# A change to a kernel

A Trainium2 kernel in raw Bass. Each change is traced through the code before it is run; then its result is given, and at the end why.

## The inputs

From the reference program:

~~~python
kernel_name = 'mk_vit_tower_d2_tok_img768_r4_a18938'
~~~

The reference program's inputs, by name, type and shape:

~~~text
x: float32 [64, 96, 96, 3]
L0_tok_gamma: float32 [3840]
L0_tok_beta: float32 [3840]
L0_tok_W: float32 [3840, 192]
L0_tok_b: float32 [192]
L0_attn_W_qkv: float32 [12, 16, 48]
L0_attn_b_qkv: float32 [12, 48]
L0_attn_W_out: float32 [192, 192]
L0_attn_b_out: float32 [192]
L0_ffn_qkv_w: float32 [192, 2304]
L0_ffn_qkv_b: float32 [2304]
L0_ffn_q_norm_w: float32 [64]
L0_ffn_q_norm_b: float32 [64]
L0_ffn_k_norm_w: float32 [64]
L0_ffn_k_norm_b: float32 [64]
L0_ffn_wg_w: float32 [192, 10]
L0_ffn_wg0_w: float32 [192, 2]
L0_ffn_wg1_w: float32 [192, 2]
L0_ffn_proj_w: float32 [768, 192]
L0_ffn_proj_b: float32 [192]
L1_attn_w_qkv: float32 [2304, 192]
L1_attn_w_out: float32 [192, 768]
L1_attn_b_out: float32 [192]
L1_attn_scale: float32 [12]
L1_ffn_w1: float32 [12, 192]
L1_ffn_w2: float32 [3072, 12]
L1_ffn_w_mfc: float32 [3072, 192]
L1_ffn_w_proj: float32 [192, 3072]
~~~

## The kernel

This version passes the check below. Parts that the changes do not touch are left out, as marked.

~~~python
from contextlib import ExitStack
import numpy as np
import concourse.bass as bass
from concourse import mybir
F32 = mybir.dt.float32
F32R = mybir.dt.float32r
BF16 = mybir.dt.bfloat16
U32 = mybir.dt.uint32
ALU = mybir.AluOpType
ACT = mybir.ActivationFunctionType
AX = mybir.AxisListType
IMAGES, SIDE, CHANNELS, PATCH = 64, 96, 3, 16
DIM, HEADS = 192, 12
PER_SIDE = SIDE // PATCH
TOKENS = PER_SIDE * PER_SIDE
GROUP_IMAGES = 3
GT = GROUP_IMAGES * TOKENS
CHUNK_IMAGES = 18
CHUNKS = 4
CHUNK_GROUPS = CHUNK_IMAGES // GROUP_IMAGES
GROUPS_LAID = CHUNKS * CHUNK_GROUPS
GROUPS = 22
IMAGES_LAID = GROUPS_LAID * GROUP_IMAGES
WIN = PATCH + 2
ROW = (SIDE + 2) * CHANNELS
WROW = WIN * CHANNELS
WSIZE = WIN * WROW
KT = WIN // 2
SHIFTS = 5
FEATS = PATCH * PATCH * CHANNELS * SHIFTS
LO = 64
HID = 3072
HT = HID // 128
TOPK = 768
GATES = 14
MASKED = -1.0e30
def build(nc, ins, out):
    with ExitStack() as ctx:
        build_in(nc, ins, out, ctx)
def build_in(nc, ins, out, ctx):
    def sem(name):
        return ctx.enter_context(nc.semaphore(name))
# ... lines 43 to 45 left out
        def __init__(self, at):
            self.at = (at + 31) // 32 * 32
        def __call__(self, name, shape, dtype=F32):
            size = int(np.prod(shape[1:])) * (2 if dtype == BF16 else 4)
            t = nc.alloc_sbuf_tensor_at(name, shape, dtype, offset=self.at)
            self.at = (self.at + size + 31) // 32 * 32
            assert self.at <= top, (name, self.at, top)
            return t
# ... lines 54 to 71 left out
    QC = 2304 + GATES
    QD = 2304
# ... lines 74 to 80 left out
    bank = [ctx.enter_context(nc.psum_tensor(f"bank{i}", [128, 512], F32)) for i in range(8)]
# ... lines 82 to 85 left out
    def phase_end(eng, name):
        eng.drain().then_inc(done[name], 1)
        eng.wait_ge(done[name], block_engines)
# ... lines 89 to 92 left out
    B = Attention("B", shared, weights=wB, qk_bias=qk_bias, v_bias=v_bias, wout=oB, bias=out_bias[0:1, 0, :],
                  **common)
    C = Attention("C", shared, weights=splitC, wout=oC, bias=out_bias[0:1, 1, :], qk_affine=qk_affine, **common)
    D = Attention("D", shared, weights=splitD, wout=oD, bias=out_bias[0:1, 2, :], head_scale=head_scale, **common)
    F = FeedForward(nc, sem, Plan(region), bank, h, ident, ones, loaded, top)
# ... lines 98 to 145 left out
        B.scalar(act, beside=prep.scalar)
# ... lines 147 to 165 left out
        B.vector(dve, beside=prep.vector)
# ... lines 167 to 177 left out
    def _(pool):
        pA.gpsimd(pool)
        phase_end(pool, "A")
        prep.gpsimd(pool)
        phase_end(pool, "B")
        C.gpsimd(pool)
        phase_end(pool, "C")
        D.gpsimd(pool)
        phase_end(pool, "D")
        F.gpsimd_norm(pool)
        phase_end(pool, "E1")
        phase_end(pool, "E2")
def phase_tokenizer(nc, ctx, sem, plan, bank, h, ident, ones, loaded, weights_at):
# ... lines 191 to 205 left out
    p.ones_set = sem("A_ones_set")
    s_sum, s_mean, s_sq, s_var, s_log, s_rstd = (sem("A_" + n) for n in ("sum", "mean", "sq", "var", "log", "rstd"))
    s_xn, s_T, s_Tev, s_out, s_h = (sem("A_" + n) for n in ("xn", "T", "Tev", "out", "h"))
    s_w, s_bias, s_bias_sb = sem("A_w"), sem("A_bias"), sem("A_bias_sb")
# ... lines 210 to 213 left out
    def window(x, w):
        return x[:, :].rearrange("p (r c) -> p r c", c=ROW)[:, :, PATCH * CHANNELS * w:PATCH * CHANNELS * w + WROW]
    def as_window(t):
        return t[:, :].rearrange("p (r c) -> p r c", c=WROW)
# ... lines 218 to 230 left out
    def vector(dve):
        TOKW = 16 * (3 + SHIFTS)
# ... lines 233 to 248 left out
        def variances(c):
            for w in range(PER_SIDE):
                n = c * PER_SIDE + w
                dve.wait_ge(s_sq, n + 1)
                if n:
                    dve.wait_ge(s_var, n)
                dve.scalar_tensor_tensor(out=as_window(squares[1]), in0=as_window(squares[0]), scalar=1.0,
                                         in1=as_window(count), op0=ALU.mult, op1=ALU.mult,
                                         accum_out=sums[:, 2, w:w + 1]).then_inc(s_var, 1)
        def evacuate(c):
            for j in range(CHUNK_GROUPS):
                n = c * CHUNK_GROUPS + j
                dve.wait_ge(s_out, n + 1)
                dve.tensor_tensor(h[:, n, :], obank[n % 2][0:GT, 0:DIM], bias_bc[:, :], ALU.add).then_inc(s_h, 1)
# ... lines 263 to 282 left out
    def scalar(act):
        for c in range(CHUNKS):
            act.wait_ge(s_mean, c + 1)
            for w in range(PER_SIDE):
                n = c * PER_SIDE + w
                if n:
                    act.wait_ge(s_var, n)
                act.activation(as_window(squares[0]), window(xraw[c % 2], w), ACT.Square,
                               bias=sums[:, 1, w:w + 1]).then_inc(s_sq, 1)
            act.wait_ge(s_var, PER_SIDE * (c + 1))
            act.activation(sums[:, 3, :], sums[:, 2, :], ACT.Ln, bias=1e-3, scale=1.0 / FEATS).then_inc(s_log, 1)
            act.wait_ge(s_log, c + 1)
            if c:
                act.wait_ge(s_xn, PER_SIDE * c)
            act.activation(sums[:, 4, :], sums[:, 3, :], ACT.Exp, scale=-0.5).then_inc(s_rstd, 1)
            for w in range(PER_SIDE):
                for q in range(3):
                    n = (c * PER_SIDE + w) * 3 + q
                    act.wait_ge(s_T, n + 1)
                    if c:
                        act.wait_ge(s_out, CHUNK_GROUPS * c)
                    act.copy(xT[:, 3 * q:3 * q + 3, :, w],
                             tbank[n % 4][0:GT, 0:3 * GT].rearrange("p (t n) -> p t n", t=3)).then_inc(s_Tev, 1)
    def gpsimd(pool):
        for c in range(CHUNKS):
            pool.wait_ge(s_rstd, c + 1)
            for w in range(PER_SIDE):
                n = c * PER_SIDE + w
                if n >= 3:
                    pool.wait_ge(s_T, 3 * (n - 2))
                pool.tensor_scalar(as_window(xn[n % 3]), window(xraw[c % 2], w), sums[:, 1, w:w + 1],
                                   sums[:, 4, w:w + 1], ALU.add, ALU.mult).then_inc(s_xn, 1)
# ... lines 315 to 350 left out
def weight_prep(nc, sem, plan, loaded, splitC, splitD):
# ... lines 352 to 354 left out
    QC = splitC[0].shape[1]
    QD = splitD[0].shape[1]
# ... lines 357 to 362 left out
    def load(sp, ins):
        sp.wait_ge(s_zero, 1)
        sp.dma_start(raw0[:, :], ins["wC"][0:128, :]).then_inc(loaded["rawC"], 16)
        sp.dma_start(raw1[0:LO, :], ins["wC"][128:192, :]).then_inc(loaded["rawC"], 16)
        sp.dma_start(raw1[LO:128, :], ins["wC"][128:192, :]).then_inc(loaded["rawC"], 16)
        sp.dma_start(rawb[64:65, :], ins["wC"][192:193, :]).then_inc(loaded["rawC"], 16)
        sp.dma_start(rawb[96:97, :], ins["wC"][192:193, :]).then_inc(loaded["rawC"], 16)
        sp.wait_ge(s_lo, 3)
        sp.dma_start(raw0[:, 0:QD], ins["wD"][0:128, :]).then_inc(loaded["rawD"], 16)
        sp.dma_start(raw1[0:LO, 0:QD], ins["wD"][128:192, :]).then_inc(loaded["rawD"], 16)
        sp.dma_start(raw1[LO:128, 0:QD], ins["wD"][128:192, :]).then_inc(loaded["rawD"], 16)
# ... lines 374 to 388 left out
    def scalar(act, g):
        if g == 5:
            act.wait_ge(s_centred, 1)
            act.copy(splitC[0][:, :], raw0[:, :]).then_inc(s_hi, 1)
        if g == 7:
            act.wait_ge(s_centred, 2)
            act.copy(splitC[2][:, :], raw1[:, :]).then_inc(s_hi, 1)
        if g == 8:
            act.wait_ge(s_centred, 3)
            act.wait_ge(s_zero2, 1)
            act.copy(splitC[3][64:65, :], rawb[64:65, :]).then_inc(s_hi, 1)
        if g == 9:
            act.copy(splitC[3][96:97, :], rawb[96:97, :]).then_inc(s_hi, 1)
        if g == 15:
            act.wait_ge(loaded["rawD"], 48)
            act.copy(splitD[0][:, :], raw0[:, 0:QD]).then_inc(s_hi, 1)
        if g == 16:
            act.copy(splitD[2][:, :], raw1[:, 0:QD]).then_inc(s_hi, 1)
# ... lines 407 to 429 left out
def nth(g, per, k):
    return g * per + k + 1
def after(eng, s, count):
    if count > 0:
        eng.wait_ge(s, count)
def attention_buffers(plan, limit):
# ... lines 436 to 446 left out
    b.xh = [plan(f"t_xh{s}", [128, 2, GT], F32R) for s in two]
    b.xl = [plan(f"t_xl{s}", [128, GT], F32R) for s in two]
    b.xe = [plan(f"t_xe{s}", [97, GT], F32R) for s in two]
    b.raw = [plan(f"t_raw{s}", [GT, 1536]) for s in two]
    b.v = [plan(f"t_v{s}", [GT, 768 + GATES]) for s in range(3)]
    b.sq = plan("t_sq", [GT, 1536])
    b.ss = [plan(f"t_ss{s}", [GT, 128]) for s in two]
    b.lg = [plan(f"t_lg{s}", [GT, 128]) for s in two]
# ... lines 455 to 459 left out
    b.nmax = plan("t_nmax", [GT, HEADS])
    b.rsum = plan("t_rsum", [GT, HEADS])
    b.rinv = plan("t_rinv", [GT, HEADS])
    b.gate = [plan(f"t_gate{s}", [GT, HEADS]) for s in two]
    b.g = [plan(f"t_g{s}", [GT, 16]) for s in two]
    b.g10 = [plan(f"t_g10{s}", [GT, 16]) for s in two]
    b.top = [plan(f"t_top{s}", [GT, 8]) for s in two]
    b.pick = [plan(f"t_pick{s}", [GT, 8]) for s in two]
    b.gone = [plan(f"t_gone{s}", [GT, 16]) for s in two]
    b.gs = [plan(f"t_gs{s}", [GT, 16]) for s in two]
    assert plan.at <= limit, (plan.at, limit)
    return b
class Attention:
    gate_ops = 19
    def __init__(self, kind, buf, weights, wout, bias, nc, sem, bank, h, ident, ones, owner, other,
                 qk_affine=None, head_scale=None, qk_bias=None, v_bias=None):
        self.kind, self.b, self.w, self.wout, self.bias = kind, buf, weights, wout, bias
        self.h, self.ident, self.ones, self.owner, self.other = h, ident, ones, owner, other
        self.qk_affine, self.head_scale, self.qk_bias, self.v_bias = qk_affine, head_scale, qk_bias, v_bias
        self.qbank, self.sbank, self.tbank = bank[0:2], bank[2:4], bank[4:6]
        self.pv = bank[6:8]
        small = kind == "B"
        self.rows = 32 if small else 64
        self.per_tile = 128 // self.rows
        self.tiles = HEADS // self.per_tile
        self.qk_uses = 2 if small else 4
        self.turns = [("x", 0, 0), ("x", 1, 0)] + [("qk", 0, u) for u in range(self.qk_uses)]
        for g in range(GROUPS + 1):
            self.turns += [("p", g - 1, c) for c in range(3)] if g else []
            self.turns += [("x", g + 2, 0)] if g + 2 < GROUPS else []
            self.turns += [("qk", g + 1, u) for u in range(self.qk_uses)] if g + 1 < GROUPS else []
        self.vd = 32 if small else 64
        self.q_per = 1 if small else 6
        self.pv_split = [3] if small else [4, 2]
        names = ("stats mv log rstd xf T Tev xh xl Q Qev sq ss norm qn S max exp rinv rg pn PV PVev "
                 "O h gate_d gate_a init").split()
        absent = {"B": "xh xl sq ss norm qn rg gate_d gate_a", "C": "", "D": "rg gate_d gate_a"}[kind].split()
        self.s = {n: sem(f"{kind}_{n}") for n in names if n not in absent}
        self.xf_ops = 1 if small else 2
        self.inits = {"B": 1, "C": 11, "D": 1}[kind]
    def turned(self, what, g, n=0):
        return self.turns.index((what, g, n)) + 1 if g >= 0 else 0
    def turn_bank(self, what, g, n=0):
        return self.tbank[self.turns.index((what, g, n)) % 2]
    def head(self, m):
        c, n = divmod(m, 3)
        return c + 4 * n if self.per_tile == 4 else c % 2 + 2 * (n + 3 * (c // 2))
    def slot(self, hd):
        return [self.head(m) for m in range(HEADS)].index(hd)
    def head_rows(self, hd):
        lo = self.rows * (hd % self.per_tile)
        return lo, lo + self.rows
    def vector(self, dve, beside=None):
        s, b, kind = self.s, self.b, self.kind
        def norm_stats(g):
            k = g % 2
            dve.bn_stats(b.stats[k][:, :], self.h[:, g, :]).then_inc(s["stats"], 1)
            after(dve, s["stats"], nth(g, 1, 0))
            dve.bn_aggr(b.mv[k][:, :], b.stats[k][:, :]).then_inc(s["mv"], 1)
        def norm_apply(g):
            k = g % 2
            x = self.h[:, g, :]
            after(dve, s["rstd"], nth(g, 1, 0))
            after(dve, s["Tev"], self.turned("x", g - 2))
            dve.tensor_scalar(b.xf[k][:, 0:DIM], x, b.mv[k][:, 0:1], b.rstd[k][:, 0:1],
                              ALU.subtract, ALU.mult).then_inc(s["xf"], 1)
            if kind != "B":
                dve.tensor_scalar(b.xf[k][:, DIM:256], x[:, 128:DIM], b.mv[k][:, 0:1], b.rstd[k][:, 0:1],
                                  ALU.subtract, ALU.mult).then_inc(s["xf"], 1)
        def split_hi(g):
            k = g % 2
            after(dve, s["Tev"], self.turned("x", g))
            after(dve, s["Q"], nth(g - 2, self.q_per, self.q_per - 1))
            dve.tensor_copy(b.xh[k][:, :, :], b.xt[k][:, :, :]).then_inc(s["xh"], 1)
            dve.tensor_copy(b.xe[k][0:LO, :], b.xt[k][0:LO, 1, :]).then_inc(s["xh"], 1)
        def squares_sum(g, m):
            k = g % 2
            after(dve, s["sq"], nth(g, 2, m))
            v = b.sq[:, 768 * m:768 * m + 768]
            if kind == "C":
                dve.tensor_reduce(b.ss[k][:, 12 * m:12 * m + 12], v.rearrange("p (a d) -> p a d", d=64),
                                  AX.X, ALU.add).then_inc(s["ss"], 1)
            else:
                dve.tensor_reduce(b.ss[k][:, 64 * m:64 * m + 64], v.rearrange("p (a d) -> p d a", d=64),
                                  AX.X, ALU.add).then_inc(s["ss"], 1)
                after(dve, s["ss"], nth(g, 4, 2 * m))
                dve.tensor_scalar(b.ss[k][:, 64 * m:64 * m + 64], b.ss[k][:, 64 * m:64 * m + 64], 1e-19, None,
                                  ALU.max).then_inc(s["ss"], 1)
        def normalise(g, m):
            k = g % 2
            v = b.raw[k][:, 768 * m:768 * m + 768].rearrange("p (a d) -> p a d", d=64)
            if kind == "C":
                after(dve, s["norm"], nth(g, 4, 2 * m + 1))
                r = b.rn[k][:, 12 * m:12 * m + 12].unsqueeze(2).to_broadcast([GT, 12, 64])
            else:
                after(dve, s["norm"], nth(g, 8, 4 * m + 3))
                r = b.rn[k][:, 64 * m:64 * m + 64].unsqueeze(1).to_broadcast([GT, 12, 64])
            dve.tensor_tensor(v, v, r, ALU.mult).then_inc(s["qn"], 1)
        def row_max(g, c):
            after(dve, s["S"], nth(g, 4, c))
            dve.tensor_reduce(b.nmax[:, 3 * c:3 * c + 3],
                              self.sbank[c % 2][0:GT, 0:3 * GT].rearrange("p (a n) -> p a n", n=GT),
                              AX.X, ALU.max, negate=True).then_inc(s["max"], 1)
        def weigh(g, c):
            k = g % 2
            sl = slice(3 * c, 3 * c + 3)
            first = self.head(3 * c)
            heads = slice(first, first + 2 * self.per_tile + 1, self.per_tile)
            after(dve, s["exp"], nth(g, 12, 3 * c + 2))
            dve.reciprocal(b.rinv[:, sl], b.rsum[:, sl]).then_inc(s["rinv"], 1)
            after(dve, s["rinv"], nth(g, 4, c))
            if kind == "C":
                if c == 0:
                    after(dve, s["gate_d"], nth(g, self.gate_ops, self.gate_ops - 1))
                dve.tensor_tensor(b.rinv[:, sl], b.rinv[:, sl], b.gate[k][:, heads], ALU.mult)\
                   .then_inc(s["rg"], 1)
                after(dve, s["rg"], nth(g, 4, c))
            p = b.p[k][:, sl, :]
            dve.tensor_tensor(p, p, b.rinv[:, sl].unsqueeze(2).to_broadcast([GT, 3, GT]),
                              ALU.mult).then_inc(s["pn"], 1)
        def residual(g):
            after(dve, s["O"], nth(g, 1, 0))
            x = self.h[:, g, :]
            dve.tensor_tensor(x, self.pv[1][0:GT, 256:256 + DIM], x, ALU.add).then_inc(s["h"], 1)
        def values_in(g):
            after(dve, s["Q"], nth(g, 1, 0))
            after(dve, s["PV"], nth(g - 3, 1, 0))
            dve.tensor_tensor(b.v[g % 3][:, 0:384], self.qbank[g % 2][0:GT, 0:384], self.v_bias[:, :], ALU.add)\
               .then_inc(s["Qev"], 1)
        def gates(g):
            k = g % 2
            n = [0]
            gv, gs, g10 = b.g[k], b.gs[k], b.g10[k]
            logits = b.v[g % 3][:, 768:768 + GATES]
            pair = lambda t: t.rearrange("p (a c) -> p a c", c=2)
            def step(instruction, needed=True):
                instruction.then_inc(s["gate_d"], 1)
                n[0] += 1
                if needed:
                    after(dve, s["gate_d"], nth(g, self.gate_ops, n[0] - 1))
            after(dve, s["Qev"], nth(g, self.q_per, 5))
            step(dve.tensor_reduce(gs[:, 0:1], logits[:, 0:10], AX.X, ALU.max), False)
            step(dve.tensor_reduce(gs[:, 1:3], pair(logits[:, 10:14]), AX.X, ALU.max))
            step(dve.tensor_scalar(gv[:, 0:10], logits[:, 0:10], gs[:, 0:1], None, ALU.subtract), False)
            step(dve.tensor_tensor(pair(gv[:, 10:14]), pair(logits[:, 10:14]),
                                   gs[:, 1:3].unsqueeze(2).to_broadcast([GT, 2, 2]), ALU.subtract))
            after(dve, s["gate_a"], nth(g, 1, 0))
            step(dve.tensor_reduce(gs[:, 0:1], gv[:, 0:10], AX.X, ALU.add), False)
            step(dve.tensor_reduce(gs[:, 1:3], pair(gv[:, 10:14]), AX.X, ALU.add))
            step(dve.reciprocal(gs[:, 3:6], gs[:, 0:3]))
            step(dve.tensor_scalar(g10[:, 0:10], gv[:, 0:10], gs[:, 3:4], None, ALU.mult), False)
            step(dve.tensor_tensor(pair(gv[:, 10:14]), pair(gv[:, 10:14]),
                                   gs[:, 4:6].unsqueeze(2).to_broadcast([GT, 2, 2]), ALU.mult))
            step(dve.max(b.top[k][:, :], g10[:, :]))
            step(dve.tensor_copy(b.pick[k][:, 0:2], b.top[k][:, 0:2]))
            step(dve.match_replace(out=b.gone[k][:, :], in_to_replace=b.pick[k][:, :], in_values=g10[:, :],
                                   imm_value=-2.0))
            step(dve.scalar_tensor_tensor(out=gv[:, 0:10], in0=b.gone[k][:, 0:10], scalar=-2.0, in1=g10[:, 0:10],
                                          op0=ALU.is_equal, op1=ALU.mult))
            step(dve.tensor_reduce(gs[:, 6:7], gv[:, 0:10], AX.X, ALU.add))
            step(dve.tensor_scalar(gs[:, 7:8], gs[:, 6:7], float(np.finfo(np.float32).eps), None, ALU.max))
            step(dve.reciprocal(gs[:, 8:9], gs[:, 7:8]))
            step(dve.tensor_scalar(gs[:, 9:10], gs[:, 8:9], gv[:, 11:12], 4.0, ALU.mult, ALU.mult))
            step(dve.tensor_scalar(b.gate[k][:, 2:12], gv[:, 0:10], gs[:, 9:10], None, ALU.mult), False)
            step(dve.tensor_scalar(b.gate[k][:, 0:2], gv[:, 12:14], gv[:, 10:11], 4.0, ALU.mult, ALU.mult), False)
            assert n[0] == self.gate_ops
        if kind == "B":
            dve.tensor_scalar(self.qk_bias[:, 0:3], self.qk_bias[:, 0:3], float(DIM) ** -0.5, None, ALU.mult)\
               .then_inc(s["init"], 1)
        if kind == "C":
            for k in range(2):
                dve.memset(b.xe[k][64:97, :].bitcast(F32), 0.0).then_inc(s["init"], 1)
                dve.memset(b.g10[k][:, :], -1.0).then_inc(s["init"], 1)
                dve.memset(b.pick[k][:, :], -1.0).then_inc(s["init"], 1)
            dve.wait_ge(s["init"], 6)
            for k in range(2):
                dve.memset(b.xe[k][64:65, :].bitcast(F32), 1.0).then_inc(s["init"], 1)
                dve.memset(b.xe[k][96:97, :].bitcast(F32), 1.0).then_inc(s["init"], 1)
        if kind == "C":
            dve.tensor_scalar(self.qk_affine[:, 0:2], self.qk_affine[:, 0:2], 0.125, None, ALU.mult)\
               .then_inc(s["init"], 1)
        if kind == "D":
            dve.reciprocal(self.head_scale[:, 6:12], self.head_scale[:, 0:6]).then_inc(s["init"], 1)
        for n in range(3):
            if n == 2:
                norm_apply(0)
            norm_stats(n)
        norm_apply(1)
        if kind == "B":
            values_in(0)
        else:
            for n in range(2):
                split_hi(n)
            for m in range(2):
                squares_sum(0, m)
                normalise(0, m)
            if kind == "C":
                gates(0)
        for g in range(GROUPS):
            more, more2 = g + 1 < GROUPS, g + 2 < GROUPS
            if more2:
                norm_apply(g + 2)
            if kind != "B" and more:
                squares_sum(g + 1, 0)
            row_max(g, 0)
            row_max(g, 1)
            if kind != "B" and more:
                normalise(g + 1, 0)
            weigh(g, 0)
            if kind != "B" and more2:
                split_hi(g + 2)
            weigh(g, 1)
            if kind != "B" and more:
                squares_sum(g + 1, 1)
            if kind == "B" and more:
                values_in(g + 1)
            row_max(g, 2)
            row_max(g, 3)
            if kind != "B" and more:
                normalise(g + 1, 1)
            weigh(g, 2)
            weigh(g, 3)
            if g + 3 < GROUPS:
                norm_stats(g + 3)
            if g:
                residual(g - 1)
            if kind == "C" and more:
                gates(g + 1)
            if beside:
                beside(dve, g)
        residual(GROUPS - 1)
    def gpsimd(self, pool):
        s, b = self.s, self.b
        def squares(g, m):
            k = g % 2
            after(pool, s["Qev"], nth(g, self.q_per, 2 * m + 1))
            if self.kind == "C":
                after(pool, s["ss"], nth(g - 1, 2, m))
            else:
                after(pool, s["ss"], nth(g - 1, 4, 2 * m))
            if m == 0:
                after(pool, s["xl"], nth(max(g, 1), 2, 1))
            v = b.raw[k][:, 768 * m:768 * m + 768]
            pool.tensor_tensor(b.sq[:, 768 * m:768 * m + 768], v, v, ALU.mult).then_inc(s["sq"], 1)
        def split_lo(g):
            k = g % 2
            after(pool, s["xh"], nth(g, 2, 0))
            if g >= 2:
                after(pool, s["sq"], nth(g - 1, 2, 1))
            elif g == 1:
                after(pool, s["xl"], nth(0, 2, 1))
            pool.tensor_tensor(b.xl[k][:, :], b.xt[k][:, 0, :], b.xh[k][:, 0, :].bitcast(F32), ALU.subtract)\
                .then_inc(s["xl"], 1)
            after(pool, s["xl"], nth(g, 2, 0))
            pool.tensor_tensor(b.xh[k][LO:128, 1, :], b.xt[k][LO:128, 1, :], b.xh[k][LO:128, 1, :].bitcast(F32),
                               ALU.subtract).then_inc(s["xl"], 1)
        for n in range(2):
            split_lo(n)
        squares(0, 0)
        squares(0, 1)
        squares(1, 0)
        for g in range(GROUPS):
            if g + 1 < GROUPS:
                squares(g + 1, 1)
            if g + 2 < GROUPS:
                split_lo(g + 2)
                squares(g + 2, 0)
    def scalar(self, act, beside=None):
        s, b, kind = self.s, self.b, self.kind
        def norm_root(g):
            k = g % 2
            after(act, s["mv"], nth(g, 1, 0))
            act.activation(b.logv[k][:, :], b.mv[k][:, 1:2], ACT.Ln, bias=1e-5).then_inc(s["log"], 1)
            after(act, s["log"], nth(g, 1, 0))
            act.activation(b.rstd[k][:, :], b.logv[k][:, :], ACT.Exp, scale=-0.5).then_inc(s["rstd"], 1)
        def copy_x(g):
            k = g % 2
            after(act, s["T"], self.turned("x", g))
            t = self.turn_bank("x", g)
            if kind == "B":
                act.copy(b.xb[k][:, :, :], t[0:LO, 0:3 * GT].rearrange("p (a n) -> p a n", a=3)).then_inc(s["Tev"], 1)
            else:
                after(act, s["xl"], nth(g - 2, 2, 1))
                after(act, s["xh"], nth(g - 2, 2, 1))
                act.copy(b.xt[k][:, :, :], t[:, 0:2 * GT].rearrange("p (a n) -> p a n", a=2)).then_inc(s["Tev"], 1)
        def copy_chunk(g, c):
            k = g % 2
            after(act, s["Q"], nth(g, self.q_per, c))
            src = self.qbank[c % 2]
            if c < 4:
                if c == 0:
                    after(act, s["T"], self.turned("qk", g - 2, self.qk_uses - 1))
                act.copy(b.raw[k][:, 384 * c:384 * c + 384], src[0:GT, 0:384]).then_inc(s["Qev"], 1)
            else:
                if c == 4:
                    after(act, s["PV"], nth(g - 3, 2, 1))
                    if kind == "C":
                        after(act, s["gate_d"], nth(g - 3, self.gate_ops, self.gate_ops - 1))
                w = 384 + (GATES if kind == "C" and c == 5 else 0)
                act.copy(b.v[g % 3][:, 384 * (c - 4):384 * (c - 4) + w], src[0:GT, 0:w]).then_inc(s["Qev"], 1)
        def roots(g, m):
# ... lines 761 to 777 left out
        def copy_qk(g, u):
            after(act, s["T"], self.turned("qk", g, u))
            if u == 0:
                after(act, s["S"], nth(g - 1, 4, 3))
            src = self.turn_bank("qk", g, u)[:, 0:3 * GT].rearrange("p (a n) -> p a n", a=3)
            dst = b.qkT[:, 3 * u:3 * u + 3, :]
            is_q = u < self.qk_uses // 2
            if kind == "B":
                for t in range(3):
                    ins = act.activation(dst[:, t, :], src[:, t, :], ACT.Identity,
                                         scale=float(DIM) ** -0.5 if is_q else 1.0,
                                         bias=self.qk_bias[:, 3 * u + t:3 * u + t + 1])
            elif kind == "C":
                n = 0 if is_q else 2
                ins = act.activation(dst, src, ACT.Identity, scale=self.qk_affine[:, n:n + 1],
                                     bias=self.qk_affine[:, n + 1:n + 2])
            elif is_q:
                for t in range(3):
                    ins = act.activation(dst[:, t, :], src[:, t, :], ACT.Copy,
                                         scale=self.head_scale[:, 6 + 3 * u + t:6 + 3 * u + t + 1])
            else:
                ins = act.copy(dst, src)
            ins.then_inc(s["Tev"], 1)
        def exps(g, c):
            after(act, s["max"], nth(g, 4, c))
            if c == 0:
                after(act, s["T"], self.turned("p", g - 2, 2))
            for n in range(3):
                m = 3 * c + n
                act.activation(b.p[g % 2][:, m, :], self.sbank[c % 2][0:GT, n * GT:(n + 1) * GT], ACT.Exp,
                               bias=b.nmax[:, m:m + 1], accum_out=b.rsum[:, m:m + 1]).then_inc(s["exp"], 1)
        def copy_p(g, c):
            after(act, s["T"], self.turned("p", g, c))
            if c == 0:
                after(act, s["PV"], nth(g - 1, len(self.pv_split), len(self.pv_split) - 1))
            src = self.turn_bank("p", g, c)[0:GT, 0:4 * GT]
            act.copy(b.pT[:, 4 * c:4 * c + 4, :], src.rearrange("p (a n) -> p a n", a=4)).then_inc(s["Tev"], 1)
        def copy_o(g, n):
            w, t0 = self.pv_split[n], 4 * n
            after(act, s["PV"], nth(g, len(self.pv_split), n))
            if n == 0:
                after(act, s["O"], nth(g - 1, 1, 0))
            act.copy(b.oT[:, t0:t0 + w, :], self.pv[n][:, 0:w * GT].rearrange("p (a n) -> p a n", a=w))\
               .then_inc(s["PVev"], 1)
        def gate_exp(g):
            k = g % 2
            after(act, s["gate_d"], nth(g, self.gate_ops, 3))
            act.activation(b.g[k][:, 0:GATES], b.g[k][:, 0:GATES], ACT.Exp).then_inc(s["gate_a"], 1)
        act.wait_ge(s["init"], self.inits)
        for n in range(3):
            norm_root(n)
        for n in range(2):
            copy_x(n)
        if kind != "B":
            for c in range(6):
                copy_chunk(0, c)
                if c in (3, 5):
                    roots(0, (c - 3) // 2)
            copy_chunk(1, 0)
            copy_chunk(1, 1)
        if kind == "C":
            gate_exp(0)
        for g in range(GROUPS + 1):
            this, before = g < GROUPS, g > 0
            chunks = kind != "B" and g + 1 < GROUPS
            if this:
                for u in range(self.qk_uses):
                    copy_qk(g, u)
            if before:
                copy_p(g - 1, 0)
            if chunks:
                copy_chunk(g + 1, 2)
            if before:
                copy_p(g - 1, 1)
            if chunks:
                copy_chunk(g + 1, 3)
                roots(g + 1, 0)
            if this:
                exps(g, 0)
            if before:
                copy_p(g - 1, 2)
            if this:
                exps(g, 1)
            if g + 2 < GROUPS:
                copy_x(g + 2)
            if before:
                copy_o(g - 1, 0)
            if this:
                exps(g, 2)
            if chunks:
                roots(g + 1, 1)
                copy_chunk(g + 1, 4)
            if this:
                exps(g, 3)
            if before and len(self.pv_split) > 1:
                copy_o(g - 1, 1)
            if chunks:
                copy_chunk(g + 1, 5)
            if g + 3 < GROUPS:
                norm_root(g + 3)
            if kind != "B" and g + 2 < GROUPS:
                copy_chunk(g + 2, 0)
                copy_chunk(g + 2, 1)
            if kind == "C" and g + 1 < GROUPS:
                gate_exp(g + 1)
            if beside:
                beside(act, g)
    def tensor(self, pe):
        s, b, kind = self.s, self.b, self.kind
        I = self.ident
        def turn_x(g):
            k = g % 2
            t = self.turn_bank("x", g)
            after(pe, s["xf"], nth(g, self.xf_ops, self.xf_ops - 1))
            after(pe, s["Tev"], self.turned("x", g) - 2)
            w = 64 if kind == "B" else 128
            for n in range(3 if kind == "B" else 2):
                mm = pe.transpose(t[0:w, n * GT:(n + 1) * GT], b.xf[k][:, w * n:w * (n + 1)], I[0:GT, 0:GT])
            mm.then_inc(s["T"], 1)
        def project(g, c):
            k = g % 2
            dst = self.qbank[(self.q_per * g + c) % 2]
            after(pe, s["Qev"], nth(g, self.q_per, c) - 2)
            if kind == "B":
                after(pe, s["Tev"], self.turned("x", g))
                for t in range(3):
                    mm = pe.matmul(dst[0:GT, 128 * t:128 * t + 128], b.xb[k][:, t, :], self.w[:, t, 2, :],
                                   start=True, stop=True)
                mm.then_inc(s["Q"], 1)
                return
            if c == 0:
                after(pe, s["xh"], nth(g, 2, 1))
                after(pe, s["xl"], nth(g, 2, 1))
            n = 384 + (GATES if kind == "C" and c == 5 else 0)
            cols = slice(384 * c, 384 * c + n)
            o = dst[0:GT, 0:n]
            hi, lo, hi2, lo2 = self.w
            last = 97 if kind == "C" else LO
            pe.matmul(o, b.xh[k][:, 0, :], hi[:, cols], start=True, stop=False)
            pe.matmul(o, b.xh[k][:, 0, :], lo[:, cols], start=False, stop=False)
            pe.matmul(o, b.xl[k][:, :], hi[:, cols], start=False, stop=False)
            pe.matmul(o, b.xh[k][:, 1, :], hi2[:, cols], start=False, stop=False)
            pe.matmul(o, b.xe[k][0:last, :], lo2[:, cols], start=False, stop=True).then_inc(s["Q"], 1)
# ... lines 921 to 935 left out
        def scores(g, c):
            o = self.sbank[c % 2]
            after(pe, s["exp"], nth(g, 12, 3 * c - 1) - 3)
            after(pe, s["Tev"], self.turned("qk", g, self.qk_uses - 1))
            lo, hi = self.head_rows(self.head(3 * c))
            pe.matmul(o[0:GT, 0:3 * GT], self.owner[lo:lo + GROUP_IMAGES, :], self.other[lo:lo + GROUP_IMAGES, :],
                      start=True, stop=True, skip_group_check=True)
            for n in range(3):
                t = self.head(3 * c + n) // self.per_tile
                mm = pe.matmul(o[0:GT, n * GT:(n + 1) * GT], b.qkT[lo:hi, t, :], b.qkT[lo:hi, self.tiles + t, :],
                               start=False, stop=True, skip_group_check=True)
            mm.then_inc(s["S"], 1)
        def turn_p(g, c):
            t = self.turn_bank("p", g, c)
            after(pe, s["Tev"], self.turned("p", g, c) - 2)
            after(pe, s["pn"], nth(g, 4, c + 1))
            for n in range(4):
                mm = pe.transpose(t[0:GT, n * GT:(n + 1) * GT], b.p[g % 2][:, 4 * c + n, :], I[0:GT, 0:GT])
            mm.then_inc(s["T"], 1)
        def values(g, n):
            k = g % 2
            per = len(self.pv_split)
            after(pe, s["PVev"], nth(g - 1, per, n))
            if n == 1:
                after(pe, s["h"], nth(g - 1, 1, 0))
            after(pe, s["Tev"], self.turned("p", g, 2))
            after(pe, s["Qev"], nth(g, self.q_per, self.q_per - 1))
            for t in range(self.pv_split[n]):
                for j in range(self.per_tile):
                    hd = (4 * n + t) * self.per_tile + j
                    lo, hi = self.head_rows(hd)
                    mm = pe.matmul(self.pv[n][lo:hi, t * GT:(t + 1) * GT], b.v[g % 3][:, self.vd * hd:self.vd * (hd + 1)],
                                   b.pT[:, self.slot(hd), :], start=True, stop=True)
            mm.then_inc(s["PV"], 1)
        def output(g):
            after(pe, s["PVev"], nth(g, len(self.pv_split), len(self.pv_split) - 1))
            after(pe, s["h"], nth(g - 1, 1, 0))
            o = self.pv[1][0:GT, 256:256 + DIM]
            for t in range(self.tiles):
                pe.matmul(o, b.oT[:, t, :], self.wout[:, t, :], start=(t == 0), stop=False)
            pe.matmul(o, self.ones[0:1, 0:GT], self.bias, start=False, stop=True).then_inc(s["O"], 1)
        for n in range(2):
            turn_x(n)
        after(pe, s["init"], self.inits)
        for c in range(self.q_per):
            project(0, c)
        if kind != "B":
            project(1, 0)
            project(1, 1)
        for u in range(self.qk_uses):
            turn_qk(0, u)
        for g in range(GROUPS + 1):
            this, before, more = g < GROUPS, g > 0, g + 1 < GROUPS
            chunks = kind != "B" and more
            if before:
                turn_p(g - 1, 0)
            if chunks:
                project(g + 1, 2)
            if before:
                turn_p(g - 1, 1)
            if chunks:
                project(g + 1, 3)
            if this:
                scores(g, 0)
            if before:
                turn_p(g - 1, 2)
            if this:
                scores(g, 1)
            if kind == "B" and more:
                project(g + 1, 0)
            if g + 2 < GROUPS:
                turn_x(g + 2)
            if before:
                values(g - 1, 0)
            if this:
                scores(g, 2)
            if chunks:
                project(g + 1, 4)
            if this:
                scores(g, 3)
            if before and len(self.pv_split) > 1:
                values(g - 1, 1)
            if chunks:
                project(g + 1, 5)
            if before:
                output(g - 1)
            if kind != "B" and g + 2 < GROUPS:
                project(g + 2, 0)
                project(g + 2, 1)
            if more:
                for u in range(self.qk_uses):
                    turn_qk(g + 1, u)
class FeedForward:
    NT = GROUPS * GT
    NI = GROUPS * GROUP_IMAGES
    BITS = 30
    UNIT = 4
    UNITS = [UNIT] * (GROUPS // UNIT) + ([GROUPS % UNIT] if GROUPS % UNIT else [])
    def __init__(self, nc, sem, plan, bank, h, ident, ones, loaded, top):
        self.h, self.ident, self.bank, self.loaded = h, ident, bank, loaded
# ... lines 1036 to 1042 left out
        self.xh = plan("f_xh", [128, 2, self.NT], F32R)
        self.xl = plan("f_xl", [128, self.NT], F32R)
        self.pooled = plan("f_pooled", [128, 2, self.NI])
        self.wu = [plan(f"f_wu{n}", [128 if n < 3 else LO, HID], F32R) for n in range(4)]
# ... lines 1047 to 1060 left out
        self.w2 = Plan_at(plan, at)("f_w2", [12, HID])
        names = ("stats mv log rstd xf T Tev xh xl pool c1 c1s ck max nmax exp rsum rinv p init cand count step "
                 "prefix eq mask mT mTev up hid dn h whi wlo").split()
        self.s = {n: sem("F_" + n) for n in names}
    def load(self, sp, ins):
        sp.dma_start(self.w1[:, 0, :], ins["w1"][0:128, :]).then_inc(self.loaded["ffn"], 16)
        sp.dma_start(self.w1[0:LO, 1, :], ins["w1"][128:192, :]).then_inc(self.loaded["ffn"], 16)
        sp.dma_start(self.w2[:, :], ins["w2"]).then_inc(self.loaded["ffn"], 16)
        sp.dma_start(self.raw[0][:, :], ins["w_mfc"][0:128, :]).then_inc(self.loaded["rawU"], 16)
        sp.dma_start(self.raw[1][0:LO, :], ins["w_mfc"][128:192, :]).then_inc(self.loaded["rawU"], 16)
        sp.dma_start(self.raw[1][LO:128, :], ins["w_mfc"][128:192, :]).then_inc(self.loaded["rawU"], 16)
        sp.dma_start(self.wd[:, :, :], ins["w_proj"]).then_inc(self.loaded["wdn"], 16)
    def cols(self, g):
        return slice(g * GT, (g + 1) * GT)
    def vector_norm(self, dve):
        s = self.s
        def stats(g):
            k = g % 2
            dve.bn_stats(self.stats[k][:, :], self.h[:, g, :]).then_inc(s["stats"], 1)
            dve.wait_ge(s["stats"], g + 1)
            dve.bn_aggr(self.mv[k][:, :], self.stats[k][:, :]).then_inc(s["mv"], 1)
        def apply(g):
            k = g % 2
            dve.wait_ge(s["rstd"], g + 1)
            if g >= 2:
                dve.wait_ge(s["T"], g - 1)
            for n, c in enumerate((slice(0, DIM), slice(128, DIM))):
                dve.tensor_scalar(self.xf[k][:, 0:DIM] if n == 0 else self.xf[k][:, DIM:256], self.h[:, g, c],
                                  self.mv[k][:, 0:1], self.rstd[k][:, 0:1], ALU.subtract, ALU.mult)\
                   .then_inc(s["xf"], 1)
        def split(g):
            k = g % 2
            dve.wait_ge(s["Tev"], g + 1)
            dve.tensor_copy(self.xh[:, :, self.cols(g)], self.xt[k][:, :, :]).then_inc(s["xh"], 1)
            dve.tensor_reduce(self.pooled[:, :, 3 * g:3 * g + 3],
                              self.xt[k][:, :, :].rearrange("p a (m n) -> p a m n", n=TOKENS), AX.X, ALU.add)\
               .then_inc(s["pool"], 1)
# ... lines 1098 to 1106 left out
    def scalar_norm(self, act):
        s = self.s
        for g in range(GROUPS + 1):
# ... lines 1110 to 1115 left out
            if g:
                m = g - 1
                act.wait_ge(s["T"], m + 1)
                if m >= 2:
                    act.wait_ge(s["pool"], m - 1)
                    act.wait_ge(s["xl"], 2 * (m - 1))
                act.copy(self.xt[m % 2][:, :, :], self.bank[m % 2][:, 0:2 * GT].rearrange("p (a n) -> p a n", a=2))\
                   .then_inc(s["Tev"], 1)
# ... lines 1124 to 1126 left out
    def gpsimd_norm(self, pool):
        s = self.s
        for g in range(GROUPS):
            k, c = g % 2, self.cols(g)
            pool.wait_ge(s["xh"], g + 1)
            if g:
                pool.wait_ge(s["xl"], 2 * g)
            pool.tensor_tensor(self.xl[:, c], self.xt[k][:, 0, :], self.xh[:, 0, c].bitcast(F32), ALU.subtract)\
                .then_inc(s["xl"], 1)
            pool.wait_ge(s["xl"], 2 * g + 1)
            pool.tensor_tensor(self.xh[LO:128, 1, c], self.xt[k][LO:128, 1, :], self.xh[LO:128, 1, c].bitcast(F32),
                               ALU.subtract).then_inc(s["xl"], 1)
        pool.wait_ge(s["xl"], 2 * GROUPS)
        pool.wait_ge(s["whi"], 1)
        pool.tensor_tensor(self.wu[1][:, :], self.raw[0][:, :], self.wu[0][:, :].bitcast(F32), ALU.subtract)\
# ... lines 1142 to 1146 left out
    def tensor_norm(self, pe):
        s = self.s
        for g in range(GROUPS):
            k = g % 2
            pe.wait_ge(s["xf"], 2 * (g + 1))
            if g >= 2:
                pe.wait_ge(s["Tev"], g - 1)
            for a in range(2):
                mm = pe.transpose(self.bank[k][:, a * GT:(a + 1) * GT], self.xf[k][:, 128 * a:128 * (a + 1)],
                                  self.ident[0:GT, 0:GT])
            mm.then_inc(s["T"], 1)
# ... lines 1158 to 1174 left out
    def scalar_select(self, act):
        s, NI, sm = self.s, self.NI, self.small
        act.wait_ge(s["c1"], 1)
        act.activation(self.c1[:, :], self.bank[6][0:12, 0:NI], ACT.Relu, scale=1.0 / TOKENS).then_inc(s["c1s"], 1)
        act.wait_ge(s["nmax"], 1)
        for c in range(HID // 512):
            act.activation(self.p[:, 512 * c:512 * c + 512], self.bank[c][0:NI, :], ACT.Exp, bias=sm[:, 6:7],
                           accum_out=sm[:, 8 + c:9 + c]).then_inc(s["exp"], 1)
        for q in range(4):
            act.wait_ge(s["mT"], q + 1)
            act.copy(self.maskT[:, 6 * q:6 * q + 6, :],
                     self.bank[q][:, 0:6 * NI].rearrange("p (a n) -> p a n", a=6)).then_inc(s["mTev"], 1)
    def vector_select(self, dve):
        s, NI, sm, w = self.s, self.NI, self.small, self.word
        CK = HID // 512
        one_bit, prefix, cand, step = (w[:, n:n + 1] for n in range(4))
        for c in range(CK):
            dve.wait_ge(s["ck"], c + 1)
            dve.tensor_reduce(sm[:, c:c + 1], self.bank[c][0:NI, :], AX.X, ALU.max).then_inc(s["max"], 1)
        dve.wait_ge(s["max"], CK)
        dve.tensor_reduce(sm[:, 6:7], sm[:, 0:CK], AX.X, ALU.max, negate=True).then_inc(s["nmax"], 1)
        dve.memset(prefix, 0).then_inc(s["init"], 1)
        dve.memset(one_bit, 1 << (self.BITS - 1)).then_inc(s["init"], 1)
# ... lines 1198 to 1224 left out
        dve.wait_ge(s["eq"], 3)
        dve.tensor_tensor_scan(self.scan[:, :], self.eq[:, :], self.eq[:, :], 0.0, ALU.add, ALU.max)\
           .then_inc(s["eq"], 1)
        dve.wait_ge(s["eq"], 4)
# ... lines 1229 to 1233 left out
    def tiles(self):
        g0 = 0
        for u, n in enumerate(self.UNITS):
            for t in range(HT):
                yield u, g0, n, t
            g0 += n
    def tensor_mlp(self, pe):
# ... lines 1241 to 1244 left out
        def up(m):
            u, g0, n, t = order[m]
            cols, f = slice(g0 * GT, (g0 + n) * GT), slice(128 * t, 128 * (t + 1))
            if m >= 4:
                pe.wait_ge(s["hid"], m - 3)
            o = self.bank[m % 4][:, 0:n * GT]
            hi, lo, hi2, lo2 = self.wu
            pe.matmul(o, hi[:, f], self.xh[:, 0, cols], start=True, stop=False)
            pe.matmul(o, lo[:, f], self.xh[:, 0, cols], start=False, stop=False)
            pe.matmul(o, hi[:, f], self.xl[:, cols], start=False, stop=False)
            pe.matmul(o, hi2[:, f], self.xh[:, 1, cols], start=False, stop=False)
            pe.matmul(o, lo2[:, f], self.xh[0:LO, 1, cols], start=False, stop=True).then_inc(s["up"], 1)
        def down(m):
            u, g0, n, t = order[m]
            pe.wait_ge(s["hid"], m + 1)
            if t == 0 and u >= 2:
                pe.wait_ge(s["h"], sum(self.UNITS[:u - 1]))
            for j in range(n):
                o = self.bank[4 + 2 * (u % 2) + j // 2][0:GT, 256 * (j % 2):256 * (j % 2) + DIM]
                mm = pe.matmul(o, self.hid[m % 4][:, j * GT:(j + 1) * GT], self.wd[:, t, :],
                               start=(t == 0 and j % 2 == 0), stop=(t == HT - 1), skip_group_check=True)
            mm.then_inc(s["dn"], 1)
        LAG = 2
# ... lines 1268 to 1272 left out
    def vector_mlp(self, dve):
# ... lines 1274 to 1276 left out
        def finish(u, g0, n):
            dve.wait_ge(s["dn"], HT * (u + 1))
            for j in range(n):
                o = self.bank[4 + 2 * (u % 2) + j // 2][0:GT, 256 * (j % 2):256 * (j % 2) + DIM]
                dve.tensor_tensor(self.h[:, g0 + j, :], o, self.h[:, g0 + j, :], ALU.add).then_inc(s["h"], 1)
        late = None
        for m, (u, g0, n, t) in enumerate(order):
# ... lines 1284 to 1287 left out
            dve.scalar_tensor_tensor(
                out=self.hid[m % 4][:, 0:n * GT].rearrange("p (a n) -> p a n", n=TOKENS),
                in0=self.bank[m % 4][:, 0:n * GT].rearrange("p (a n) -> p a n", n=TOKENS), scalar=0.0,
                in1=self.maskT[:, t, i0:i0 + ni].unsqueeze(2).to_broadcast([128, ni, TOKENS]),
                op0=ALU.max, op1=ALU.mult).then_inc(s["hid"], 1)
            if t == 4 and late:
                finish(*late)
            if t == HT - 1:
                late = (u, g0, n)
        finish(*late)
    def scalar_mlp(self, act):
        pass
    def store(self, sp, out, stored):
        flat = out.rearrange("b n d -> (b n) d")
        total = IMAGES * TOKENS
        for g in range(GROUPS):
            rows = min(GT, total - g * GT)
            sp.wait_ge(self.s["h"], g + 1)
            sp.dma_start(flat[g * GT:g * GT + rows, :], self.h[0:rows, g, :]).then_inc(stored, 16)
        sp.wait_ge(stored, 16 * GROUPS)
def Plan_at(plan, at):
    return type(plan)(at)
def layouts(x, L0_tok_gamma, L0_tok_beta, L0_tok_W, L0_tok_b, L0_attn_W_qkv, L0_attn_b_qkv, L0_attn_W_out,
# ... lines 1311 to 1315 left out
    A = {}
# ... lines 1317 to 1323 left out
    def by_window(v):
        v = np.asarray(v).reshape(PATCH, PATCH, SHIFTS, CHANNELS, -1)
        o = np.zeros((SHIFTS, WIN, WIN, CHANNELS, v.shape[-1]), f)
        for k, (r, c) in enumerate(places):
            o[k, r:r + PATCH, c:c + PATCH] = v[:, :, k]
        return np.ascontiguousarray(o.reshape(SHIFTS, KT, GT, -1).transpose(2, 0, 1, 3))
# ... lines 1330 to 1345 left out
    A["v_bias"] = np.tile(bias[2].reshape(1, 384), (GT, 1))
# ... lines 1347 to 1357 left out
    A["qk_affine"] = np.ascontiguousarray(np.stack([np.tile(np.asarray(v), 2) for v in (
# ... lines 1359 to 1369 left out
    def quadrants(t):
        return np.tile(np.concatenate([t, np.zeros((32 - GROUP_IMAGES, t.shape[1]), t.dtype)]), (4, 1))
    A["owner"] = quadrants(np.repeat(np.eye(GROUP_IMAGES, dtype=f), TOKENS, 1))
    A["other"] = quadrants(np.tile(np.repeat((1 - np.eye(GROUP_IMAGES)) * MASKED, TOKENS, 1), (1, 3)).astype(f))
    return A
def kernel(**inputs):
    import concourse.bacc as bacc
    from concourse.bass_utils import run_bass_kernel_spmd
    arrays = layouts(**inputs)
    nc = bacc.Bacc("TRN2", target_bir_lowering=False, num_devices=1)
    ins = {name: nc.dram_tensor(f"in_{name}", a.shape, mybir.dt.from_np(a.dtype), kind="ExternalInput").ap()
           for name, a in arrays.items()}
    out = nc.dram_tensor("out_tokens", (IMAGES, TOKENS, DIM), F32, kind="ExternalOutput").ap()
    build(nc, ins, out)
    r = run_bass_kernel_spmd(nc, [{f"in_{name}": a for name, a in arrays.items()}], core_ids=[0])
    return r.results[0]["out_tokens"]
~~~

## The check

Each version is built for the chip and then run in the instruction-level simulator with its race detector on. The run must end, and the outputs must be finite and agree with the reference within bounds. A version can fail by a data race, a semaphore race, a deadlock, NaN or inf, wrong values, a read of memory that it has not written, or a refusal by the build. The simulator fills memory that was never written with NaN and refuses most reads of bytes that still belong to an earlier tile.

## Change 1, to the kernel above

~~~diff
--- before.py
+++ after.py
@@ -485,8 +485,8 @@
         self.qk_uses = 2 if small else 4
         self.turns = [("x", 0, 0), ("x", 1, 0)] + [("qk", 0, u) for u in range(self.qk_uses)]
         for g in range(GROUPS + 1):
+            self.turns += [("x", g + 2, 0)] if g + 2 < GROUPS else []
             self.turns += [("p", g - 1, c) for c in range(3)] if g else []
-            self.turns += [("x", g + 2, 0)] if g + 2 < GROUPS else []
             self.turns += [("qk", g + 1, u) for u in range(self.qk_uses)] if g + 1 < GROUPS else []
         self.vd = 32 if small else 64
         self.q_per = 1 if small else 6
@@ -655,19 +655,21 @@
                 normalise(0, m)
             if kind == "C":
                 gates(0)
+        norm_stats(3)
+        norm_apply(2)
         for g in range(GROUPS):
+            if g + 4 < GROUPS:
+                norm_stats(g + 4)
             more, more2 = g + 1 < GROUPS, g + 2 < GROUPS
-            if more2:
-                norm_apply(g + 2)
             if kind != "B" and more:
                 squares_sum(g + 1, 0)
             row_max(g, 0)
+            if kind != "B" and more2:
+                split_hi(g + 2)
             row_max(g, 1)
             if kind != "B" and more:
                 normalise(g + 1, 0)
             weigh(g, 0)
-            if kind != "B" and more2:
-                split_hi(g + 2)
             weigh(g, 1)
             if kind != "B" and more:
                 squares_sum(g + 1, 1)
@@ -680,7 +682,7 @@
             weigh(g, 2)
             weigh(g, 3)
             if g + 3 < GROUPS:
-                norm_stats(g + 3)
+                norm_apply(g + 3)
             if g:
                 residual(g - 1)
             if kind == "C" and more:
@@ -697,15 +699,15 @@
                 after(pool, s["ss"], nth(g - 1, 2, m))
             else:
                 after(pool, s["ss"], nth(g - 1, 4, 2 * m))
-            if m == 0:
-                after(pool, s["xl"], nth(max(g, 1), 2, 1))
+            if m == 1 or g == 0:
+                after(pool, s["xl"], nth(min(max(g + 1, 1), GROUPS - 1), 2, 1))
             v = b.raw[k][:, 768 * m:768 * m + 768]
             pool.tensor_tensor(b.sq[:, 768 * m:768 * m + 768], v, v, ALU.mult).then_inc(s["sq"], 1)
         def split_lo(g):
             k = g % 2
             after(pool, s["xh"], nth(g, 2, 0))
             if g >= 2:
-                after(pool, s["sq"], nth(g - 1, 2, 1))
+                after(pool, s["sq"], nth(g - 1, 2, 0))
             elif g == 1:
                 after(pool, s["xl"], nth(0, 2, 1))
             pool.tensor_tensor(b.xl[k][:, :], b.xt[k][:, 0, :], b.xh[k][:, 0, :].bitcast(F32), ALU.subtract)\
@@ -719,10 +721,11 @@
         squares(0, 1)
         squares(1, 0)
         for g in range(GROUPS):
+            if g + 2 < GROUPS:
+                split_lo(g + 2)
             if g + 1 < GROUPS:
                 squares(g + 1, 1)
             if g + 2 < GROUPS:
-                split_lo(g + 2)
                 squares(g + 2, 0)
     def scalar(self, act, beside=None):
         s, b, kind = self.s, self.b, self.kind
@@ -824,7 +827,7 @@
             after(act, s["gate_d"], nth(g, self.gate_ops, 3))
             act.activation(b.g[k][:, 0:GATES], b.g[k][:, 0:GATES], ACT.Exp).then_inc(s["gate_a"], 1)
         act.wait_ge(s["init"], self.inits)
-        for n in range(3):
+        for n in range(4):
             norm_root(n)
         for n in range(2):
             copy_x(n)
@@ -843,6 +846,8 @@
             if this:
                 for u in range(self.qk_uses):
                     copy_qk(g, u)
+            if g + 2 < GROUPS:
+                copy_x(g + 2)
             if before:
                 copy_p(g - 1, 0)
             if chunks:
@@ -858,8 +863,6 @@
                 copy_p(g - 1, 2)
             if this:
                 exps(g, 1)
-            if g + 2 < GROUPS:
-                copy_x(g + 2)
             if before:
                 copy_o(g - 1, 0)
             if this:
@@ -873,8 +876,8 @@
                 copy_o(g - 1, 1)
             if chunks:
                 copy_chunk(g + 1, 5)
-            if g + 3 < GROUPS:
-                norm_root(g + 3)
+            if g + 4 < GROUPS:
+                norm_root(g + 4)
             if kind != "B" and g + 2 < GROUPS:
                 copy_chunk(g + 2, 0)
                 copy_chunk(g + 2, 1)
@@ -987,6 +990,8 @@
         for g in range(GROUPS + 1):
             this, before, more = g < GROUPS, g > 0, g + 1 < GROUPS
             chunks = kind != "B" and more
+            if g + 2 < GROUPS:
+                turn_x(g + 2)
             if before:
                 turn_p(g - 1, 0)
             if chunks:
@@ -1003,8 +1008,6 @@
                 scores(g, 1)
             if kind == "B" and more:
                 project(g + 1, 0)
-            if g + 2 < GROUPS:
-                turn_x(g + 2)
             if before:
                 values(g - 1, 0)
             if this:
~~~

### Trace

1. Hunks in order.
 - `turns`: `("x", g+2)` moves ahead of the three `p` turns; this renumbers the `x` and `p` turns that it swaps, with their Tev/T targets and `tbank` parity.
 - DVE before the loop: adds `norm_stats(3)` and `norm_apply(2)` after the `values_in(0)` / `gates(0)` branch (`stats`, `mv`, `rstd`, `xf`). At the loop top, `norm_stats(g+4)` replaces `norm_apply(g+2)`. `split_hi(g+2)` moves between `row_max(g,0)` and `row_max(g,1)`.
 - DVE late in the loop: `norm_apply(g+3)` replaces `norm_stats(g+3)`.
 - Pool `squares`: the `xl` wait moves to `m == 1 or g == 0`, with target `nth(min(max(g+1,1),21),2,1)`.
 - Pool `split_lo`: the `sq` wait for g >= 2 drops from m=1 to m=0.
 - Pool loop: `split_lo(g+2)` moves ahead of `squares(g+1,1)`.
 - ACT prologue: `for n in range(4): norm_root(n)` instead of 3.
 - ACT loop: `copy_x(g+2)` moves up to follow `copy_qk`; `norm_root(g+4)` replaces `norm_root(g+3)`.
 - PE loop: `turn_x(g+2)` moves to the top.

2. Turn numbering. For B, `turns` starts x0, x1, qk0.0, qk0.1; trip 0 then adds x2, qk1.0, qk1.1; trip 1 adds x3, p0.0, p0.1, p0.2, qk2.0, qk2.1.
 PE issues `turn_x(g+2)`, the `turn_p(g-1, .)` calls, then `turn_qk(g+1, .)`, which is the same order.
 ACT copies `copy_qk(g)`, `copy_x(g+2)`, then `copy_p(g-1, 0..2)`, and the qk copies of g+1 open the next trip. The lists agree; at trip 21 the `x` entries vanish on both sides. `turn_x` keeps its wait on `turned - 2`, so the two-bank reuse stays covered. The body of `turn_qk` is left out and is not guessed at.

3. DVE depth of `mv[k]`, two slots. Does `norm_stats(g+4)` overwrite `mv[g % 2]` while g+2 still needs it?
 For g=0, `norm_apply(2)` has already been issued on the same queue; it waited `rstd >= 3`, and ACT produces that after its Ln read `mv[0]`. For a middle trip g=10, `norm_apply(12)` was issued late in trip 9, before `norm_stats(14)`. The skill states that VectorE's queue is strict FIFO, so the wait on `stats` that `norm_stats` makes between its `bn_stats` and the overwriting `bn_aggr` also covers the last reader, issued before that `bn_stats`. At the end, `g + 4 < GROUPS` stops at g=17, writing index 21; `norm_apply(g+3)` ends at g=18, also 21. Index counts 0..21 are complete.

4. ACT prologue. `norm_root(3)` is new here: `after(act, s["mv"], nth(g, 1, 0))` gives `mv >= 4`. Who supplies the fourth increment?
 Only `dve.bn_aggr(...).then_inc(s["mv"], 1)` in `norm_stats` does. Each Attention object has its own semaphores, `sem(f"{kind}_{n}")`, so B starts from its own `B_mv`.
 DVE's opening for B runs: the init scaling of `qk_bias`; `norm_stats(0)`; `norm_stats(1)`; at n=2 `norm_apply(0)` then `norm_stats(2)`; `norm_apply(1)`; `values_in(0)`; and only then the new `norm_stats(3)`. The third `mv` increment comes before `values_in(0)`, the fourth after it.

5. Can `values_in(0)` finish without ACT getting past `norm_root(3)`?
 It opens with `after(dve, s["Q"], nth(g, 1, 0))`, so Q >= 1. Q is incremented by PE in `project(0, 0)`. For B that begins `after(pe, s["Tev"], self.turned("x", g))`, and `turned("x", 0)` is 1, so Tev >= 1.
 Tev is incremented only by `copy_x`, `copy_qk` and `copy_p`, all on ACT. The first, `copy_x(0)`, stands in `for n in range(2): copy_x(n)`, after the whole `norm_root` loop. Nothing in `scalar` before that loop copies anything; only `act.wait_ge(s["init"], self.inits)` stands there.

6. Running it with values:
 - ACT: init 1 arrives; `norm_root(0)`, `(1)`, `(2)` pass with mv 1, 2, 3; `norm_root(3)` waits for mv 4.
 - DVE: `norm_apply(0)` and `(1)` receive rstd 1 and 2; their Tev targets are 0 because `turned` of a negative index returns 0. DVE then stands at `values_in(0)` with Q = 0.
 - PE: `turn_x(0)` and `turn_x(1)` have targets 1-2 and 2-2, so no Tev wait; they issue after xf 1 and 2. `project(0,0)` waits for Tev 1, now 0.
 The cycle is ACT (mv) -> DVE (Q) -> PE (Tev) -> ACT. Each engine waits in its own stream, so nothing later on a queue can overtake.
 Could `beside` feed it? `beside(dve, g)` and `beside(act, g)` run only inside the trips, after these waits. The earlier loop allowed this opening because `range(3)` needed only mv 3, present before `values_in(0)`.

7. Kinds C and D would meet the same shape: `split_hi(0)` waits for Tev 1 before `norm_stats(3)`, and `copy_x(0)` is behind `norm_root(3)`. Phase B comes earlier, so its stop is met first.

8. Pool edits, briefly. For `squares(0, m)`, the target is xl >= 4, met by `split_lo(0)` and `(1)`. In trip g, `split_lo(g+2)` brings xl to 2g+6 and `squares(g+1,1)` asks 2(g+2)+2 = 2g+6; at the last trip the min gives 44. The `split_lo(g+2)` wait on `squares(g+1,0)` refers to an instruction issued earlier on Pool. No fresh cycle appears there.

9. `split_hi(g+2)` after `row_max(g,0)`: it needs `copy_x(g+2)`, now before `exps(g,0)`, and `Q` of group g, all projected earlier. It also overwrites `xh[k]`, but `copy_x(g+2)` has waited on `xl` and `xh` of g. This closes.

10. Weighing: the loop-body moves hold up in what is printed. The prologue does not. The wait for mv 4 in phase B is unsatisfiable on every schedule, since the cycle consists of program order and semaphore waits alone, with all deciding lines printed. No race or value fault of the change can precede it. The forecast is a deadlock at the start of block B.

Verdict before the run: it deadlocks (chance of passing: 2 in 100).

### Result

The version deadlocked.

~~~text
DeadlockException: Deadlock detected!
simulate(): machine quiescent with 32 timeline(s) still parked — deadlock:
  core 0 I-10465: parked on SemWait { wait: SyncWait { sync_type: semaphore, id: 139, ant_name: Some("B_mv"), wait_mode: sem_ge_imm, wait_value: Some(4), wait_reg: None }, receive_overhead_ns: 8 }
  core 0 I-15187: parked on SemWait { wait: SyncWait { sync_type: semaphore, id: 145, ant_name: Some("B_Q"), wait_mode: sem_ge_imm, wait_value: Some(1), wait_reg: None }, receive_overhead_ns: 7 }
[cut]
~~~

## Trying a fix

Steps 4 to 6 found it. `B_mv` wait value 4 is ACT in `norm_root(3)`; `B_Q` wait value 1 is DVE in `values_in(0)`, ahead of the added `norm_stats(3)`. The message is cut after these. Moving that call behind `norm_apply(1)` also frees C and D.

~~~diff
--- before.py
+++ after.py
@@ -646,4 +646,5 @@
             norm_stats(n)
         norm_apply(1)
+        norm_stats(3)
         if kind == "B":
             values_in(0)
@@ -656,5 +657,4 @@
             if kind == "C":
                 gates(0)
-        norm_stats(3)
         norm_apply(2)
         for g in range(GROUPS):
~~~

`mv` reaches 4 before DVE waits for Q or Tev, so `copy_x(0)` can run. Slot 1 is free: `norm_apply(1)` precedes `norm_stats(3)`, whose wait on `stats` before the overwrite of `mv[1]` covers that read, and the rstd wait of `norm_apply(1)` covers ACT's read. `norm_apply(2)` stays behind the branch, where Tev 1 is available. Counts and space are unchanged. The remaining risk is a fault in the moved loop turns or Pool waits that the early stop hid, or in the left-out `turn_qk`. Chance of passing: 88 in 100.

The patched version passed the check.

The run confirms that the patched order ends with correct values and no reported race in blocks B, C and D; the patched version was not run on a chip. The patch cures the fault: only `norm_stats(3)` moves, no wait is added or dropped, and every other line of the change stays. The risk named for the left-out `turn_qk` rested on unseen lines, and the check found nothing there.

## Why change 1 failed

Each stream runs its waits in program order, as the code shows, so an increment that stands behind a wait cannot serve a wait of another engine that must be passed before the first wait can be met. Before the change `range(3)` needed only mv 3, and `norm_stats(2)` supplied it ahead of `values_in(0)`. The Trainium skill's page on debugging hangs names unsatisfiable semaphore waits as a cause, so a chip would hang too; not run.

The trace in hindsight. The trace's forecast of a deadlock was right, and steps 4 to 6 decided it: mv stops at 3.

Step 2 is false at "at trip 21 the `x` entries vanish": `g + 2 < GROUPS` with `GROUPS` of 22 last holds at trip 19, so they already vanish at trip 20. The order it compared still agrees.

Step 7 on C and D follows from the printed order but was not reached in the failing version. The body of `turn_qk` stayed unseen, and the stop in block B did not depend on it.

To carry over. When a software pipeline's prologue is deepened on one engine, check that the producer's extra item is issued before any wait of the producer that depends, directly or through other engines, on the consumer getting past its wait for that item.
